# A change to a kernel

A Trainium2 kernel in Tile. Each change is traced through the code before it is run; then its result is given, and at the end why.

## The reference

~~~python
import numpy as np
import jax
import jax.numpy as jnp
def _softmax(x, axis=-1):
    return jax.nn.softmax(x, axis=axis)
def _gelu(x):
    return jax.nn.gelu(x, approximate=True)
def _silu(x):
    return jax.nn.silu(x)
def _sigmoid(x):
    return jax.nn.sigmoid(x)
def _layernorm(x, axis=-1, eps=1e-5):
    m = jnp.mean(x, axis=axis, keepdims=True)
    v = jnp.var(x, axis=axis, keepdims=True)
    return (x - m) / jnp.sqrt(v + eps)
def _scatter_add(tgt, idx, src, axis=0):
    return tgt.at[idx].add(src)
def _segment_sum(src, seg, n):
    return jax.ops.segment_sum(src, seg, n)
kernel_name = 'mk_adj_preln_d2_adj_512_f8782f'
def setup_inputs(seed: int = 0):
    np.random.seed(seed)
    _w = jnp.asarray
    def _rec_inputs():
        import jax
        import jax.numpy as jnp
        _gk = jax.random.key(seed)
        x = -0.0005207 + 1.001 * jax.random.normal(jax.random.fold_in(_gk, 1), (4096, 512), jnp.float32)
        _a = jax.random.bernoulli(jax.random.fold_in(_gk, 2), 0.000976562, (4096, 4096))
        _a = jnp.logical_or(_a, jnp.swapaxes(_a, -1, -2))
        _a = jnp.logical_or(_a, jnp.eye(4096, dtype=bool))
        adj = _a.astype(jnp.int32)
        return x, adj
    x, adj = _rec_inputs()
    def _L0_gnn_setup():
        import jax, jax.numpy as jnp
        import numpy as np
        N = 4096
        IN_FEAT = 512
        EMBED = 512
        HEADS = 8
        HEAD_DIM = EMBED // HEADS
        SCALING = HEAD_DIM ** (-0.5)
        key = jax.random.key(seed)
        ks = jax.random.split(key, 7)
        x = jax.random.normal(ks[0], (N, IN_FEAT), dtype=jnp.float32)
        adj = jax.random.randint(ks[1], (N, N), 0, 2, dtype=jnp.int32)
        s = 0.04
        WQ = jax.random.normal(ks[2], (EMBED, IN_FEAT), dtype=jnp.float32) * s
        WK = jax.random.normal(ks[3], (EMBED, IN_FEAT), dtype=jnp.float32) * s
        WV = jax.random.normal(ks[4], (EMBED, IN_FEAT), dtype=jnp.float32) * s
        we = jax.random.normal(ks[5], (1, HEAD_DIM), dtype=jnp.float32) * 0.1
        be = jnp.zeros((1,), dtype=jnp.float32)
        return {'x': x, 'adj': adj, 'WQ': WQ, 'WK': WK, 'WV': WV, 'we': we, 'be': be}
    _L0_gnn_all = _L0_gnn_setup()
    _L0_gnn_in = {k: v for k, v in _L0_gnn_all.items() if k in ('WQ', 'WK', 'WV', 'we', 'be', )}
    del _L0_gnn_all
    def _L1_gnn_setup():
        import jax, jax.numpy as jnp
        import numpy as np
        N, D_IN, D_OUT = (8192, 512, 512)
        key = jax.random.key(seed)
        ks = jax.random.split(key, 8)
        scale_in = 1.0 / np.sqrt(D_IN)
        scale_cat = 1.0 / np.sqrt(2 * D_OUT)
        return {'x': jax.random.normal(ks[0], (N, D_IN), dtype=jnp.float32), 'adj': jax.random.randint(ks[1], (N, N), 0, 2, dtype=jnp.int32), 'W_self': jax.random.uniform(ks[2], (D_IN, D_OUT), jnp.float32, -scale_in, scale_in), 'b_self': jax.random.uniform(ks[3], (D_OUT,), jnp.float32, -scale_in, scale_in), 'W_nb': jax.random.uniform(ks[4], (D_IN, D_OUT), jnp.float32, -scale_in, scale_in), 'b_nb': jax.random.uniform(ks[5], (D_OUT,), jnp.float32, -scale_in, scale_in), 'W_comb': jax.random.uniform(ks[6], (2 * D_OUT, D_OUT), jnp.float32, -scale_cat, scale_cat), 'b_comb': jax.random.uniform(ks[7], (D_OUT,), jnp.float32, -scale_cat, scale_cat)}
    _L1_gnn_all = _L1_gnn_setup()
    _L1_gnn_in = {k: v for k, v in _L1_gnn_all.items() if k in ('W_self', 'b_self', 'W_nb', 'b_nb', 'W_comb', 'b_comb', )}
    del _L1_gnn_all
    return {
        "x": x,
        "adj": adj,
        "L0_gnn_WQ": _L0_gnn_in["WQ"],
        "L0_gnn_WK": _L0_gnn_in["WK"],
        "L0_gnn_WV": _L0_gnn_in["WV"],
        "L0_gnn_we": _L0_gnn_in["we"],
        "L0_gnn_be": _L0_gnn_in["be"],
        "L1_gnn_W_self": _L1_gnn_in["W_self"],
        "L1_gnn_b_self": _L1_gnn_in["b_self"],
        "L1_gnn_W_nb": _L1_gnn_in["W_nb"],
        "L1_gnn_b_nb": _L1_gnn_in["b_nb"],
        "L1_gnn_W_comb": _L1_gnn_in["W_comb"],
        "L1_gnn_b_comb": _L1_gnn_in["b_comb"],
    }
def reference(x, adj, L0_gnn_WQ, L0_gnn_WK, L0_gnn_WV, L0_gnn_we, L0_gnn_be, L1_gnn_W_self, L1_gnn_b_self, L1_gnn_W_nb, L1_gnn_b_nb, L1_gnn_W_comb, L1_gnn_b_comb):
    import jax
    import jax.numpy as jnp
    def _L0_gnn_ref(x, adj, WQ, WK, WV, we, be):
        import jax, jax.numpy as jnp
        import numpy as np
        N = 4096
        IN_FEAT = 512
        EMBED = 512
        HEADS = 8
        HEAD_DIM = EMBED // HEADS
        SCALING = HEAD_DIM ** (-0.5)
        n = x.shape[0]
        Q = (x @ WQ.T).reshape(n, HEADS, HEAD_DIM).transpose(1, 0, 2)
        K = (x @ WK.T).reshape(n, HEADS, HEAD_DIM).transpose(1, 0, 2)
        V = (x @ WV.T).reshape(n, HEADS, HEAD_DIM).transpose(1, 0, 2)
        energy = Q @ we.T + be
        attn = jnp.einsum('hqd,hkd->hqk', Q, K) * SCALING + energy
        attn = attn + jnp.where(adj > 0, 0.0, -jnp.inf)
        attn = jax.nn.softmax(attn, axis=-1)
        hard = (attn == jnp.max(attn, axis=-1, keepdims=True)).astype(jnp.float32) / HEADS
        out = jnp.einsum('hqk,hkd->hqd', hard, V)
        return out.transpose(1, 0, 2).reshape(n, EMBED)
    def _L1_gnn_ref(x, adj, W_self, b_self, W_nb, b_nb, W_comb, b_comb):
        import jax, jax.numpy as jnp
        import numpy as np
        N, D_IN, D_OUT = (8192, 512, 512)
        mask = (adj > 0).astype(x.dtype)
        deg = jnp.sum(mask, axis=1, keepdims=True)
        agg = mask @ x / jnp.maximum(deg, 1.0)
        self_f = x @ W_self + b_self
        nb_f = agg @ W_nb + b_nb
        combined = jnp.concatenate([self_f, nb_f], axis=-1)
        out = combined @ W_comb + b_comb
        return jax.nn.relu(out)
    h = jnp.maximum(_layernorm(x, axis=-1), 0.0)
    x = x + _L0_gnn_ref(h, adj, L0_gnn_WQ, L0_gnn_WK, L0_gnn_WV, L0_gnn_we, L0_gnn_be)
    h = jnp.maximum(_layernorm(x, axis=-1), 0.0)
    x = x + _L1_gnn_ref(h, adj, L1_gnn_W_self, L1_gnn_b_self, L1_gnn_W_nb, L1_gnn_b_nb, L1_gnn_W_comb, L1_gnn_b_comb)
    return x
_drawn_inputs = setup_inputs
def setup_inputs(seed=0):
    import zlib
    import numpy as np
    out = dict(_drawn_inputs(seed))
    spreads = {}
    factors = {'L1_gnn_b_self': 8.0, 'L1_gnn_b_nb': 7.842, 'L1_gnn_b_comb': 4.748}
    for name, (base, spread) in spreads.items():
        noise = np.random.default_rng([zlib.crc32(name.encode()), seed]).standard_normal(out[name].shape)
        drawn = base * np.exp(spread * noise) if base else spread * noise
        out[name] = jnp.asarray(drawn.astype(out[name].dtype))
    for name, factor in factors.items():
        out[name] = (out[name] * factor).astype(out[name].dtype)
    return out
~~~

## The kernel

This version passes the check below. Parts that the changes do not touch are left out, as marked.

~~~python
from contextlib import ExitStack
import concourse.bass as bass
import concourse.tile as tile
from concourse import mybir
from concourse.bass import ds, ts
from concourse.masks import make_identity
from concourse._compat import with_exitstack
F32 = mybir.dt.float32
BF16 = mybir.dt.bfloat16
I32 = mybir.dt.int32
AF = mybir.ActivationFunctionType
ALU = mybir.AluOpType
AX = mybir.AxisListType
PSUM = bass.MemoryType.PSUM
DRAM = bass.MemoryType.DRAM
P = 128
D = 512
NC = D // P
H = 8
HD = D // H
# ... lines 21 to 25 left out
    st = pool.tile([P, n, 6], F32, tag="ln_st", name="ln_st")
# ... lines 27 to 69 left out
):
    nc = tc.nc
    N = x.shape[0]
    KT = N // P
    TB = 4
# ... lines 75 to 81 left out
    QCH = 1024
    dram = ctx.enter_context(tc.tile_pool(name="dram", bufs=1, space=DRAM))
# ... lines 84 to 94 left out
    with ExitStack() as l0:
# ... lines 96 to 99 left out
        with ExitStack() as pa:
            wp = pa.enter_context(tc.tile_pool(name="w", bufs=1))
            ap = pa.enter_context(tc.tile_pool(name="a", bufs=2))
            pst = pa.enter_context(tc.tile_pool(name="pst", bufs=2, space=PSUM))
            psm = pa.enter_context(tc.tile_pool(name="psm", bufs=4, space=PSUM))
# ... lines 105 to 126 left out
            for b in range(NB):
# ... lines 128 to 140 left out
                for w_s, isq in ((wq_s, True), (wk_s, False)):
                    for e in range(NC):
                        pm = psm.tile([P, TB * P], F32, tag="pm", name="pm")
# ... lines 144 to 166 left out
                for t in range(TB):
                    pm = psm.tile([P, H, HD], F32, tag="pm", name="pv")
# ... lines 169 to 196 left out
        with ExitStack() as pb:
            bp = pb.enter_context(tc.tile_pool(name="b", bufs=2))
            b3 = pb.enter_context(tc.tile_pool(name="b3", bufs=3))
# ... lines 200 to 202 left out
            def load_tile(g, qt):
# ... lines 204 to 208 left out
                for j in range(N // QCH):
                    at = b3.tile([P, QCH], I32, tag="adj", name="adj")
# ... lines 211 to 235 left out
            def scores(u, j):
                g, qt, pr = u["at"]
                for s in range(2):
                    pss = ps_s.tile([P, CH], F32, tag=f"ps{s}", name=f"ps{s}")
                    u["ps"][s] = pss
                    nc.tensor.matmul(
                        pss,
                        u["qT"][s * HD : (s + 1) * HD, pr, :],
                        kT[s * HD : (s + 1) * HD, pr, ts(j, CH)],
                        start=True,
                        stop=True,
                    )
                for s in range(2):
                    h = 4 * g + 2 * pr + s
                    nc.scalar.activation(
                        u["S"][s][:, ts(j, CH)],
                        u["ps"][s],
                        AF.Identity,
                        bias=e_all[:, qt, h : h + 1],
                        scale=HD**-0.5,
                    )
# ... lines 257 to 283 left out
            def values(u, k, hT):
                g, qt, pr = u["at"]
# ... lines 286 to 314 left out
            for ti in range(len(tiles) + 1):
                for pr in range(2):
# ... lines 317 to 347 left out
                    if prev is not None:
                        values(prev, NK - 1, hT)
                        pg, pqt, ppr = prev["at"]
# ... lines 351 to 364 left out
    with ExitStack() as l1:
# ... lines 366 to 372 left out
        with ExitStack() as pf:
            fp = pf.enter_context(tc.tile_pool(name="fold", bufs=1))
            pst = pf.enter_context(tc.tile_pool(name="pst1", bufs=2, space=PSUM))
            psm = pf.enter_context(tc.tile_pool(name="psm1", bufs=4, space=PSUM))
            wS = fp.tile([P, NC, D], F32, tag="wS", name="wS")
            wN = fp.tile([P, NC, D], F32, tag="wN", name="wN")
            bb = fp.tile([P, D], F32, tag="bb", name="bb")
            nc.sync.dma_start(bb, bcomb.rearrange("(o d) -> o d", o=1).to_broadcast([P, D]))
            with tc.tile_pool(name="foldtmp", bufs=1) as ft:
                for k, (wT, bias, dst) in enumerate(((wselfT, bself, wS), (wnbT, bnb, wN))):
# ... lines 383 to 391 left out
                    for i in range(NC):
                        pm = psm.tile([P, D], F32, tag="pm", name="pmw")
# ... lines 394 to 399 left out
                    pm = psm.tile([P, D], F32, tag="pm", name="pmb")
# ... lines 401 to 406 left out
            for qt in range(KT):
# ... lines 408 to 416 left out
                pg = psm.tile([P, D], F32, tag="pm", name="pg")
                pr_ = psm.tile([P, D], F32, tag="pm", name="pr")
# ... lines 419 to 423 left out
                split3(nc, fq, pg, Gs[:, qt, 0, :], Gs[:, qt, 1, :], Gs[:, qt, 2, :], [P, D])
                nc.vector.tensor_tensor(R[:, qt, :], pr_, bb, ALU.add)
        with ExitStack() as pc:
            cp = pc.enter_context(tc.tile_pool(name="c", bufs=3))
            psc = pc.enter_context(tc.tile_pool(name="psc", bufs=2, space=PSUM))
            for qt in range(KT):
                mT = cp.tile([P, KT, P], BF16, tag="mT1", name="mT1")
                nc.sync.dma_start(mT, mT_d[qt])
                x1 = cp.tile([P, D], F32, tag="x1", name="x1")
                nc.sync.dma_start(x1, x1_d[ts(qt, P), :])
# ... lines 434 to 440 left out
                y = cp.tile([P, D], F32, tag="y", name="y")
                nc.vector.scalar_tensor_tensor(
                    y, pa_, rdeg[:, qt : qt + 1], R[:, qt, :], ALU.mult, ALU.add
                )
                nc.vector.scalar_tensor_tensor(y, y, 0.0, x1, ALU.max, ALU.add)
                nc.gpsimd.dma_start(out[ts(qt, P), :], y)
SEG = 256
NPL = 4096 // SEG
# ... lines 449 to 457 left out
M_X = ROW
ROWX = ROW + D
VKX = D + ROWX
CAPS = (24, 15, 14, 13, 12, 12, 12, 11, 11, 11, 10, 10, 10, 10, 9, 9,
        9, 9, 9, 8, 8, 8, 8, 8, 7, 7, 7, 7, 6, 6, 6, 5)
# ... lines 463 to 469 stand in the diff
def stats_of(nc, pool, x, mv):
    st = pool.tile([P, 6], F32, tag="st_s", name="st_s")
    nc.vector.bn_stats(st, x)
    nc.vector.bn_aggr(mv, st)
def newton(nc, pool, v, r, n, steps):
    c = pool.tile([P, n], F32, tag="nw_c", name="nw_c")
    for _ in range(steps):
        nc.vector.tensor_tensor(c, r, r, ALU.mult)
        nc.vector.tensor_tensor(c, c, v, ALU.mult)
        nc.vector.tensor_scalar(c, c, -0.5, 1.5, ALU.mult, ALU.add)
        nc.vector.tensor_tensor(r, r, c, ALU.mult)
@with_exitstack
def sparse_path(
    ctx, tc, x, adj, wqT, wkT, wvT, we, be, wselfT, bself, wnbT, bnb, wcomb, bcomb, out
):
    nc = tc.nc
    N = x.shape[0]
    KT = N // P
    TB = 2
    NB = KT // TB
    dram = ctx.enter_context(tc.tile_pool(name="sdram", bufs=1, space=DRAM))
    K_d = dram.tile([N + P, VKX], F32, tag="K_d", name="K_d")
    G_d = dram.tile([N + P, D], F32, tag="G_d", name="G_d")
    W_d = dram.tile([N, SEG], F32, tag="W_d", name="W_d")
    X1_d = dram.tile([N, 2, D], F32, tag="X1_d", name="X1_d")
    cp = ctx.enter_context(tc.tile_pool(name="sconst", bufs=1))
    ident = cp.tile([P, P], F32, tag="sid", name="sid")
    make_identity(nc, ident)
    identb = cp.tile([P, P], BF16, tag="sidb", name="sidb")
    beb = cp.tile([P, 1], F32, tag="sbe", name="sbe")
    hio = cp.tile([P, H], F32, tag="hio", name="hio")
    nc.gpsimd.iota(hio, [[1, H]], base=0, channel_multiplier=0, allow_small_or_imprecise_dtypes=True)
    ones = cp.tile([P, P], F32, tag="s1", name="s1")
    nc.vector.memset(ones, 1.0)
    flags = cp.tile([P, KT], F32, tag="flags", name="flags")
    nc.vector.memset(flags, 0.0)
    nfl = [0]
    def flag_col():
        nfl[0] += 1
        return flags[:, nfl[0] - 1 : nfl[0]]
    perm = cp.tile([P, KT], I32, tag="perm", name="perm")
    sidx = cp.tile([P, KT, LIST], I32, tag="sidx", name="sidx")
    smeta = cp.tile([P, KT, 8], F32, tag="smeta", name="smeta")
    cnts = cp.tile([P, KT], F32, tag="cnts", name="cnts")
    bb = cp.tile([P, D], F32, tag="sbb", name="sbb")
    wp = ctx.enter_context(tc.tile_pool(name="sw", bufs=1))
# ... lines 516 to 527 stand in the diff
        nc.sync.dma_start(t, w.rearrange("(c p) f -> p c f", p=P))
        ws[name] = t
    def project(dst, h, w):
        for c in range(NC):
            nc.tensor.matmul(dst, h[:, c, :], w[:, c, :], start=(c == 0), stop=(c == NC - 1))
    with ExitStack() as pa:
        pa.enter_context(tc.manual_schedule())
        lp = pa.enter_context(tc.tile_pool(name="sl", bufs=1))
        li = pa.enter_context(ExitStack())
        ap = li.enter_context(tc.tile_pool(name="sa", bufs=2))
        l3 = pa.enter_context(ExitStack())
        a3 = l3.enter_context(tc.tile_pool(name="sa3", bufs=4))
        pst = pa.enter_context(tc.tile_pool(name="spst", bufs=2, space=PSUM))
        psm = pa.enter_context(tc.tile_pool(name="spsm", bufs=4, space=PSUM))
        psw = pa.enter_context(tc.tile_pool(name="spsw", bufs=2, space=PSUM))
        XB = 4
        st = [dict() for _ in range(KT)]
# ... lines 545 to 548 left out
        def load_adj(t):
            halves = []
            for j in range(2):
                k = (2 * t + j) % 7
# ... lines 553 to 559 stand in the diff
        def no_self(t):
            j, c = divmod(t * P, N // 2)
            blk = st[t]["adj"][j][:, c : c + P]
            st[t]["own"] = ap.tile([P, P], I32, tag="own", name="own", bufs=3)
# ... lines 564 to 567 left out
            nc.gpsimd.affine_select(
                out=blk, in_=blk, pattern=[[1, P]], compare_op=ALU.not_equal, fill=0,
# ... lines 570 to 572 left out
        bcs = [cp.tile([P, NC], F32, tag=f"bc{k}", name="bc") for k in range(2)]
# ... lines 574 to 584 left out
        for s in range(NPL):
            nc.vector.tensor_scalar(planes[:, s, :], ident, float(2 ** (s + 8)), None, ALU.mult)
        meta = lp.tile([P, KT, META], F32, tag="meta", name="meta")
        nc.gpsimd.memset(meta, 0.0)
        jrow = lp.tile([P, SEG], BF16, tag="jrow", name="jrow")
        nc.gpsimd.iota(jrow, [[1, SEG]], base=0, channel_multiplier=0, allow_small_or_imprecise_dtypes=True)
# ... lines 591 to 655 left out
        def stats(t):
# ... lines 657 to 699 left out
            pv = ps.tile([P, D], F32, tag="pm", name="pv")
# ... lines 701 to 703 left out
            vs = pool.tile([P, D], F32, tag="gs", name="vs")
# ... lines 705 to 788 left out
        def on(step, t, *args):
            if 0 <= t < KT:
                step(t, *args)
# ... lines 792 to 803 left out
        for t in range(KT):
            on(load_x, t + 2 * XB)
            on(load_adj, t + 2)
# ... lines 807 to 810 left out
            on(no_self, t + 1)
            on(masks, t, 0)
            on(turned_copy, t)
            on(masks, t, 1)
            on(of_self, t)
            on(norm, t + 1)
            on(keys_out, t - 1)
            if t - 1 in EARLY_V:
                values_out(t - 1, st[t - 1]["pv"], ap, nc.gpsimd)
            on(words_out, t - 2)
            on(pack, t - 1)
            on(keys, t)
            if t in EARLY_V:
                st[t]["pv"] = values(t, psm)
            on(turned, t + 1)
# ... lines 826 to 829 left out
            on(words_top, t - 2)
            on(stats, t + 2 * XB - 1)
            if t % XB == 0 and t + XB < KT:
                deviations(t + XB)
            if t - 1 in BATCHES[1:]:
                if decoding:
                    decode_some(99)
                k = BATCHES.index(t - 1)
                decoding = decode(BATCHES[k - 1], BATCHES[k] - BATCHES[k - 1])
            if decoding:
                decode_some(2 if t < 28 else 4)
        load_w("wq", wqT, "w_a")
        for b in range(4):
            n = (KT - FROM_X) * P // 4
# ... lines 844 to 854 stand in the diff
            for t in late_v[:n]:
                values_out(t, values(t, psm), fo, nc.scalar)
            del late_v[:n]
        rk = pa.enter_context(tc.tile_pool(name="srk", bufs=1))
# ... lines 859 to 862 left out
        rank = rk.tile([P, KT], I32, tag="rank", name="rank")
        nc.vector.tensor_scalar(rank, degc, float(BINS - 1), None, ALU.min)
# ... lines 865 to 873 left out
        pts = [psm.tile([P, HF], F32, tag="pm", name="r_pt") for k in range(2)]
        for k in range(2):
            nc.tensor.matmul(pts[k], onesb, ohf[:, ts(k, HF)], start=True, stop=True)
            nc.scalar.copy(tot[:, ts(k, HF)], pts[k])
        pps = [psm.tile([P, HF], F32, tag="pm", name="r_pp") for k in range(2)]
# ... lines 879 to 886 left out
        nc.vector.tensor_tensor_scan(
            acc[:, 1:], one[:, 1:], tot[:, : BINS * KT - 1], 0.0, ALU.mult, ALU.add
# ... lines 889 to 891 left out
        more_values(4)
        nc.vector.tensor_tensor(acc, acc, ohf, ALU.mult)
        nc.vector.tensor_reduce(
            degc, acc.rearrange("p (b t) -> p t b", b=BINS), AX.X, ALU.add
        )
        nc.vector.tensor_copy(rank, degc)
        ri = rk.tile([P, 2, KT], I32, tag="r_i", name="r_i")
# ... lines 899 to 917 left out
        nc.vector.tensor_tensor(
            tk[:, :, 1, :], ohr, pio[:, 0:KT].unsqueeze(2).to_broadcast([P, KT, KT]), ALU.mult
        )
        pp = psm.tile([P, 2, KT], F32, tag="pm", name="r_pm")
        for t in range(KT):
# ... lines 923 to 929 stand in the diff
        decode_some(99)
        p0 = rk.tile([P, KT], F32, tag="r_p0", name="r_p0")
        nc.vector.tensor_copy(p0, pp[:, 0, :])
        nc.vector.scalar_tensor_tensor(perm, pp[:, 1, :], float(P), p0, ALU.mult, ALU.add)
    with ExitStack() as pb:
        gp = pb.enter_context(tc.tile_pool(name="sg", bufs=4))
        bp = pb.enter_context(tc.tile_pool(name="sb", bufs=2))
        xp = pb.enter_context(tc.tile_pool(name="sbx", bufs=8))
        psq = pb.enter_context(tc.tile_pool(name="spsq", bufs=2, space=PSUM))
        pst = pb.enter_context(tc.tile_pool(name="spst2", bufs=2, space=PSUM))
        psm = pb.enter_context(tc.tile_pool(name="spsm2", bufs=3, space=PSUM))
        psk = pb.enter_context(tc.tile_pool(name="spsk", bufs=1, space=PSUM))
        pb.enter_context(tc.manual_schedule())
        def gather(dst, src, idx, at=0):
            last[0] = nc.gpsimd.indirect_dma_start(
                out=dst, out_offset=None, in_=src,
                in_offset=bass.IndirectOffsetOnAxis(ap=idx, axis=0), element_offset=at,
            )
            if at:
                beyond.append(last[0])
# ... lines 950 to 952 left out
        def put_rows(dst, r, src):
            if puts and puts[-1] is last[0]:
                nc.gpsimd.memset(gap, 0.0)
            new = nc.gpsimd.indirect_dma_start(
                out=dst, out_offset=bass.IndirectOffsetOnAxis(ap=perm[:, r : r + 1], axis=0),
                in_=src, in_offset=None,
            )
            for old in puts:
                tc.declare_no_dep(new.ins, old.ins, reason="disjoint rows")
            puts.append(new)
            last[0] = new
        puts, last = [], [None]
        gap = cp.tile([P, 1], F32, tag="gap", name="gap")
        def transposed(src):
            pt = pst.tile([P, NC, P], F32, tag="tr", name="tr")
            for c in range(NC):
                nc.tensor.transpose(pt[:, c, :], src[:, ts(c, P)], ident)
            return pt
# ... lines 971 to 977 stand in the diff
                st[r]["own"] = own
            else:
                km = xp.tile([P, ROWX], F32, tag="km", name="km", bufs=8)
                gather(km, K_d[:, :], perm[:, r : r + 1], D)
# ... lines 982 to 984 left out
        def query_norm(r):
            s = st[r]
            nc.scalar.copy(smeta[:, r, :], s["km"][:, D + M_DEG : D + M_DEG + 8])
            s["hq"] = bp.tile([P, D], F32, tag="hn", name="hq")
            nc.scalar.activation(
                s["hq"], s["xg"], AF.Relu, bias=smeta[:, r, M_LN + 1 - M_DEG : M_LN + 2 - M_DEG],
                scale=smeta[:, r, M_LN - M_DEG : M_LN + 1 - M_DEG],
# ... lines 992 to 994 left out
        def query_copy(r):
            s = st[r]
            s["hqT"] = bp.tile([P, NC, P], F32, tag="hqT", name="hqT")
            nc.scalar.copy(s["hqT"], s["hqp"])
        def query(r):
            s = st[r]
            s["q"] = psq.tile([P, D], F32, tag="q", name="q")
            project(s["q"], s["hqT"], ws["wq"])
        def key_gathers(r):
            S = CAPS[r]
            tiles = [(st[r]["km"][:, 0:D].unsqueeze(1), 0, 1)]
            todo = []
            for g0 in range(1, S, GRP):
                g = min(GRP, S - g0)
                if r in fused:
                    kv = big[:, ds(others(r) + (g0 - 1) * 2 * D, g * 2 * D)].rearrange(
                        "p (g d) -> p g d", d=2 * D
                    )
                    for i in range(g):
                        todo.append((kv[:, i, :], K_d[:, :], sidx[:, r, g0 + i : g0 + i + 1]))
                    tiles.append((kv[:, :, D:], g0, g))
                    continue
                kg = gp.tile([P, GRP, D], F32, tag="kg", name="kg")
                for i in range(g):
                    todo.append((kg[:, i, :], K_d[:, :], sidx[:, r, g0 + i : g0 + i + 1], D))
                tiles.append((kg[:, :g, :], g0, g))
            st[r]["kg"] = tiles
            return todo
        def value_gathers(r):
            s = st[r]
            s["o"] = xp.tile([P, D], F32, tag="o", name="o", bufs=3)
            return [(s["o"][:, ts(h, HD)], V_h, s["vi"][:, h : h + 1]) for h in range(H)]
        V_h = K_d.rearrange("n (a d) -> (n a) d", d=HD)
        def own_values(r):
            s = st[r]
            s["o"] = xp.tile([P, D], F32, tag="o", name="o", bufs=3)
            if r in wide:
# ... lines 1032 to 1038 stand in the diff
                pr = bp.tile([P, GRP, D], F32, tag="pr", name="pr", bufs=1)
                nc.vector.tensor_tensor(
                    pr[:, :g, :], s["q"].unsqueeze(1).to_broadcast([P, g, D]), kk, ALU.mult
                )
                nc.vector.tensor_reduce(
# ... lines 1044 to 1049 stand in the diff
            S = CAPS[r]
            sc = s["sc"]
            idf = s["km"][:, D : D + LIST]
            pen = s["km"][:, D + M_PEN : D + M_PEN + LIST]
            nc.vector.tensor_tensor(
                sc[:, :S, :], sc[:, :S, :], pen[:, :S].unsqueeze(2).to_broadcast([P, S, H]),
                ALU.add,
            )
            m = bp.tile([P, H], F32, tag="m", name="m")
            nc.vector.tensor_reduce(
                m, sc[:, :S, :].rearrange("p s h -> p h s"), AX.X, ALU.max
            )
            nc.vector.tensor_tensor(
                sc[:, :S, :], sc[:, :S, :], m.unsqueeze(1).to_broadcast([P, S, H]), ALU.subtract
            )
            scf = sc[:, :S, :].rearrange("p s h -> p (s h)")
            if r in fused:
                best = psk.tile([P, LISTV, H], F32, tag="best", name="best")[:, :S, :]
                bf = best.rearrange("p s h -> p (s h)")
                nc.vector.tensor_scalar(bf, scf, TIE, None, ALU.is_ge)
                for k in range(1, S):
                    nc.vector.copy_predicated(
                        s["o"].rearrange("p (h d) -> p h d", h=H),
                        best[:, k, :].bitcast(I32).unsqueeze(2).to_broadcast([P, H, HD]),
                        big[:, ds(others(r) + (k - 1) * 2 * D, D)].rearrange(
                            "p (h d) -> p h d", h=H
                        ),
                    )
                nc.vector.tensor_reduce(cnts[:, r : r + 1], bf, AX.X, ALU.add)
                return
            nc.vector.tensor_scalar(scf, scf, TIE, None, ALU.is_ge)
            nc.vector.tensor_reduce(cnts[:, r : r + 1], scf, AX.X, ALU.add)
            nc.vector.tensor_tensor(
                sc[:, :S, :], sc[:, :S, :], idf[:, :S].unsqueeze(2).to_broadcast([P, S, H]),
                ALU.mult,
            )
            win = bp.tile([P, H], F32, tag="win", name="win")
            nc.vector.tensor_reduce(
                win, sc[:, :S, :].rearrange("p s h -> p h s"), AX.X, ALU.add
            )
            nc.vector.tensor_scalar(win, win, float(N - 1), float(VKX // HD), ALU.min, ALU.mult)
# ... lines 1091 to 1093 left out
        def layer1_stats(r):
# ... lines 1095 to 1099 left out
            stats_of(nc, bp, xo, mv)
            v = bp.tile([P, 1], F32, tag="v1", name="v1")
            nc.vector.tensor_scalar(v, mv[:, 1:2], EPS, None, ALU.add)
            rs = bp.tile([P, 1], F32, tag="rs1", name="rs1")
            nc.scalar.activation(rs, v, AF.Sqrt)
            s.update(xo=xo, mv=mv, v=v, rs=rs)
        def layer1_norm(r):
# ... lines 1107 to 1109 left out
            newton(nc, bp, v, rs, 1, 1)
            nb = bp.tile([P, 1], F32, tag="nb1", name="nb1")
            nc.vector.scalar_tensor_tensor(nb, mv[:, 0:1], -1.0, rs, ALU.mult, ALU.mult)
            hn = bp.tile([P, D], F32, tag="hn1", name="hn1", bufs=3)
            nc.scalar.activation(hn, xo, AF.Relu, bias=nb, scale=rs)
            s["hn"] = hn
        def layer1_turn(r):
            st[r]["hnp"] = transposed(st[r]["hn"])
        def layer1_copy(r):
            s = st[r]
            s["hT1"] = bp.tile([P, NC, P], F32, tag="hT1", name="hT1")
            nc.scalar.copy(s["hT1"], s["hnp"])
        def layer1(r):
            s = st[r]
            for k, w in (("pg", wN), ("pr", wS)):
                s[k] = psm.tile([P, D], F32, tag="pm", name=k)
                project(s[k], s["hT1"], w)
        def layer1_move(r):
            s = st[r]
            s["gs"] = bp.tile([P, D], F32, tag="gs", name="gs")
            nc.scalar.copy(s["gs"], s["pg"])
        def layer1_out(r):
            s = st[r]
            own = bp.tile([P, D], F32, tag="own", name="own")
            nc.vector.scalar_tensor_tensor(
                own, s["pg"], smeta[:, r, M_RD + 1 - M_DEG : M_RD + 2 - M_DEG], bb,
                ALU.mult, ALU.add,
            )
            nc.vector.tensor_tensor(own, s["pr"], own, ALU.add)
            nc.sync.dma_start(X1_d[ts(r, P), 1, :], own)
# ... lines 1140 to 1154 stand in the diff
                for c in range(NC):
                    nc.vector.tensor_copy(
                        fb[:, ts(c, P)], bcs[k][:, c : c + 1].to_broadcast([P, P])
# ... lines 1158 to 1185 stand in the diff
        def dense_turn(wg):
            wT = wp.tile([P, 2, DENSE, P], I32, tag="w_a", name="wT")
            for a in range(0, DENSE, 2):
                pt = pst.tile([P, NC, P], F32, tag="tr", name="tr")
                for h in range(2):
                    for b in range(2):
                        nc.tensor.transpose(pt[:, 2 * h + b, :], wg[:, a + b, ts(h, P)], ident)
                nc.vector.tensor_copy(
                    wT[:, :, a : a + 2, :], pt.rearrange("p (h b) q -> p h b q", h=2)
                )
            return wT
        fused, apart = list(range(VTILE, KT)), list(range(VTILE))
        turns = apart[:FIRST]
        left, last_tiles, m = apart[FIRST:], fused[-3:], KT - FIRST - 3
        n = m - len(left)
        for k in range(m):
            f = (k + 1) * n // m
            turns.append(fused[f - 1] if f > k * n // m else left.pop(0))
        turns += last_tiles
# ... lines 1205 to 1211 stand in the diff
        ready, tail = [], []
        for r in turns:
            p = pos[r]
            if r in fused:
                ready.append((p + 1, p, r))
            else:
                v = p + 3 if p + 2 > FIRST and turns[p + 2] in apart else p + 2
                plan["value"][r] = v
                ready.append((v + 1, p, r))
        i = 0
        while ready:
            ripe = sorted(e for e in ready if e[0] <= i)
            for e in ripe[: 2 if i >= KT - 4 else 1]:
                ready.remove(e)
# ... lines 1226 to 1232 stand in the diff
                    tail.append(r)
            i += 1
        def on(step, i):
            if 0 <= i < KT:
                return step(turns[i])
            return []
        def late(step, kind, i):
            out_ = []
            for r in turns:
# ... lines 1242 to 1260 stand in the diff
                    for g in q[:n]:
                        gather(*g)
                    del q[:n]
            on(rows, i + 5)
# ... lines 1265 to 1348 stand in the diff
        psd = pd.enter_context(tc.tile_pool(name="spsd", bufs=1, space=PSUM))
        order = pd.enter_context(ExitStack())
        order.enter_context(tc.manual_schedule())
        dacc = [psd.tile([P, D], F32, tag=f"da{r}", name="da") for r in range(DENSE)]
        masks, keys = {}, {}
        def dense_mask(s):
            mk = gp.tile([P, 2, DENSE, P], F32, tag="mk", name="mk")
            nc.vector.tensor_scalar(
                mk.rearrange("p h b q -> p (h b q)").bitcast(I32),
                wT.rearrange("p h b q -> p (h b q)"), 22 - s, 0x40000000,
# ... lines 1359 to 1361 left out
        def dense_keys(s):
            gk = gp.tile([P, 2, D], F32, tag="gk", name="gk")
            nc.scalar.dma_start(
                gk, G_d[ds(s * SEG, SEG), :].rearrange("(h p) f -> p h f", p=P)
            )
            keys[s] = gk
        def dense_sum(s):
            todo = [(h, r) for h in range(2) for r in range(DENSE)]
            if s == NPL - 1:
                todo.sort(key=lambda hr: hr[1])
            for h, r in todo:
                nc.tensor.matmul(
# ... lines 1374 to 1388 stand in the diff
            nc.vector.scalar_tensor_tensor(y, y, 0.0, x1, ALU.max, ALU.add)
            done.append((r, y))
        def put():
            put_rows(out[:, :], *done.pop(0))
        def total(g, n):
            acc = dp.tile([P, D], F32, tag="acc", name="acc", bufs=2)
            nc.vector.tensor_reduce(
                acc, g[:, 0:n, :].rearrange("p n f -> p f n"), AX.X, ALU.add
            )
            return acc
        def halved(g, n):
            while n > 1:
# ... lines 1401 to 1406 left out
        half = cp.tile([P, DENSE], F32, tag="half", name="half")
        nc.vector.tensor_scalar(half, smeta[:, 0:DENSE, M_RD - M_DEG], 0.5, None, ALU.mult)
        done = []
        puts.clear()
# ... lines 1411 to 1417 left out
        calls = 0
        pace = 11
        x1s = {}
        for r in range(DENSE, KT):
            n = CAPS[r] - 1
# ... lines 1423 to 1429 stand in the diff
                put()
            acc = (total if r < KT - 1 else halved)(gg, n)
            finish(r, acc, smeta[:, r, M_RD - M_DEG : M_RD + 1 - M_DEG], x1s.pop(r))
            calls += n + 1
            while s < NPL and calls >= pace * (s - 2):
# ... lines 1435 to 1437 left out
        while done:
            put()
        for k in range(DENSE):
            finish(k, dacc[k], half[:, k : k + 1], x1s.pop(k))
            put()
        order.close()
    return nc.values_load(fi[0:1, 0:1], min_val=0, max_val=P)
def kernel_body(tc, *args):
    left = sparse_path(tc, *args)
    with tc.If(left > 0):
        general_path(tc, *args)
def program(arrays):
# ... lines 1450 to 1455 left out
    args.append(
# ... lines 1457 to 1478 left out
~~~

## The check

Each version is built for the chip and then run in the instruction-level simulator with its race detector on. The run must end, and the outputs must be finite and agree with the reference within bounds. A version can fail by a data race, a semaphore race, a deadlock, NaN or inf, wrong values, a read of memory that it has not written, or a refusal by the build. The simulator fills memory that was never written with NaN and refuses most reads of bytes that still belong to an earlier tile. Tile gives a tile its slot at its first write; tiles of one tag take their slots in the order in which the code first writes them, while other ready work may be reordered; a deadlock over slots is found when the kernel is built. The race detector takes semaphore waits and drains, with what follows from them, as order. Queue order serves between TensorE's matmuls and transposes, except in the row-tile case below; on another engine it does not order a compute instruction's write after an earlier compute instruction's read, whatever the distance. It also counts as data races, when nothing orders them, two engines on one PSUM bank and 32-partition quadrant, reads included; two matmuls from different row tiles of one tiling mode into one bank and quadrant; and two Pool instructions in which different Q7 cores both read or both write the same 16 partitions, the cores being counted from each operand's start partition. A wait on an engine's compute instruction covers its earlier compute instructions. Most reads of SBUF or PSUM bytes last written under another tensor's name are refused, padding included.

## Change 1, to the kernel above

~~~diff
--- before.py
+++ after.py
@@ -463,7 +463,7 @@
 GRP = 4
 VTILE = 16
 LISTV = CAPS[VTILE]
-FIRST = 7
+FIRST = 4
 GMAX = 10
 DENSE = 8
 MAGIC = 0x5F3759DF
@@ -516,12 +516,33 @@
     EARLY_V = list(range(1, KT - 1, 2))
     late_v = [t for t in range(KT) if t not in EARLY_V]
     RING = 3
-    room = wp.tile([P, KT * D], F32, tag="hT_R", name="hTall")
+    SOON = 5
+    room = wp.tile([P, KT * D], F32, tag="hT_R", name="room")
+    HALF_R = KT * D // 2
     def hT(t):
-        k = RING + late_v0.index(t) if t in late_v0 else EARLY_V.index(t) % RING
-        return room[:, ts(k, D)].rearrange("p (c q) -> p c q", q=P)
+        if t in EARLY_V:
+            at = EARLY_V.index(t) % RING * D
+        else:
+            k = late_v0.index(t)
+            at = (RING + k) * D if k < SOON else HALF_R + (k - SOON) * D
+        return room[:, at : at + D].rearrange("p (c q) -> p c q", q=P)
     late_v0 = list(late_v)
-    spare = room[:, (RING + len(late_v)) * D :]
+    END_R = HALF_R + (len(late_v) - SOON) * D
+    spare = [
+        room[:, at : at + N // 2]
+        for at in (HALF_R - N, HALF_R - N // 2, END_R)
+    ]
+    assert (RING + SOON) * D <= HALF_R - N and END_R + N // 2 <= KT * D
+    F = room[:, 0:HALF_R].rearrange("p (c f) -> p c f", f=D)
+    def load_fold(k):
+        nc.sync.dma_start(
+            F[:, ds(2 * k * NC, NC), :],
+            (wselfT, wnbT)[k].rearrange("(c p) f -> p c f", p=P),
+        )
+        nc.sync.dma_start(
+            F[:, ds((2 * k + 1) * NC, NC), :],
+            wcomb[ts(k, D), :].rearrange("(c p) f -> p c f", p=P),
+        )
     ws = {}
     def load_w(name, w, tag):
         t = wp.tile([P, NC, D], F32, tag=tag, name=name)
@@ -553,7 +574,7 @@
                 if k < 4:
                     at = a3.tile([P, N // 2], I32, tag="adjt", name="adjt")
                 else:
-                    at = spare[:, ts(k - 4, N // 2)].bitcast(I32)
+                    at = spare[k - 4].bitcast(I32)
                 nc.sync.dma_start(at, adj[ts(t, P), ts(j, N // 2)])
                 halves.append(at)
             st[t]["adj"] = halves
@@ -844,11 +865,12 @@
             nc.sync.dma_start(
                 K_d[ds(FROM_X * P + b * n, n), D + M_X : VKX], x[ds(FROM_X * P + b * n, n), :]
             )
-        for t in late_v[6:]:
+        for t in late_v[SOON:]:
             nc.sync.dma_start(K_d[ts(t, P), 0:D], zero)
         nc.sync.dma_start(bb, bcomb.rearrange("(o d) -> o d", o=1).to_broadcast([P, D]))
         for b, bias in zip(bcs, (bself, bnb)):
             nc.sync.dma_start(b, bias.rearrange("(c p) -> p c", p=P))
+        load_fold(1)
         l3.close()
         fo = pa.enter_context(tc.tile_pool(name="sfo", bufs=3))
         def more_values(n):
@@ -923,7 +945,7 @@
             nc.tensor.matmul(
                 pp, ohp[:, t, :], tk[:, t], start=(t == 0), stop=(t == KT - 1)
             )
-        more_values(2)
+        more_values(SOON - 4)
         decode_some(99)
         words_top(KT - 1)
         decoding = decode(BATCHES[-2], KT - BATCHES[-2])
@@ -971,7 +993,7 @@
         st = [dict() for _ in range(KT)]
         def rows(r):
             if r in wide:
-                k = OWNS - 1 - fused.index(r) % OWNS
+                k = wide.index(r) % OWNS
                 own = big[:, OWN0 + k * VKX : OWN0 + (k + 1) * VKX]
                 gather(own, K_d[:, :], perm[:, r : r + 1])
                 km = own[:, D:VKX]
@@ -1032,7 +1054,7 @@
                 nc.scalar.copy(s["o"], s["own"][:, 0:D])
             else:
                 gather(s["o"], K_d[:, :], perm[:, r : r + 1])
-        def scores(r):
+        def scores(r, within):
             s = st[r]
             sc = bp.tile([P, LIST, H], F32, tag="sc", name="sc", bufs=1)
             for kk, g0, g in s["kg"]:
@@ -1044,6 +1066,9 @@
                     sc[:, g0 : g0 + g, :],
                     pr[:, :g, :].rearrange("p g (h d) -> p g h d", h=H), AX.X, ALU.add,
                 )
+                if g0:
+                    within()
+                    within = lambda: None
             s["sc"] = sc
         def winners(r):
             s = st[r]
@@ -1140,15 +1165,6 @@
         def scatter(r):
             put_rows(G_d[:, :], r, st[r]["gs"])
             st[r] = None
-        def load_fold():
-            for k, wT in enumerate((wselfT, wnbT)):
-                nc.sync.dma_start(
-                    F[:, ds(2 * k * NC, NC), :], wT.rearrange("(c p) f -> p c f", p=P)
-                )
-                nc.sync.dma_start(
-                    F[:, ds((2 * k + 1) * NC, NC), :],
-                    wcomb[ts(k, D), :].rearrange("(c p) f -> p c f", p=P),
-                )
         def load_bias():
             for k in range(2):
                 fb = bp.tile([P, D], F32, tag="own", name="fb")
@@ -1158,28 +1174,27 @@
                     )
                 fbs.append(fb)
         fbs = []
-        folded = []
-        def fold(*parts):
-            for k, i, pm in folded:
-                if i < NC:
-                    nc.scalar.copy((wS, wN)[k][:, i, :], pm)
-                else:
-                    nc.vector.tensor_tensor(bb, pm, bb, ALU.add)
-            folded.clear()
-            for k, i in parts:
-                pm = psm.tile([P, D], F32, tag="pm", name="pmw")
-                if i < NC:
-                    left = F[:, ds(2 * k * NC, NC), ts(i, P)]
-                else:
-                    left = fbs[k].rearrange("p (c q) -> p c q", q=P)
-                project(pm, left, F[:, ds((2 * k + 1) * NC, NC), :])
-                folded.append((k, i, pm))
+        biased = []
+        def fold(k, i):
+            pm = psm.tile([P, D], F32, tag="pm", name="pmw")
+            if i < NC:
+                left = F[:, ds(2 * k * NC, NC), ts(i, P)]
+            else:
+                left = fbs[k].rearrange("p (c q) -> p c q", q=P)
+            project(pm, left, F[:, ds((2 * k + 1) * NC, NC), :])
+            if i < NC:
+                nc.scalar.copy((wS, wN)[k][:, i, :], pm)
+            else:
+                biased.append(pm)
+        def fold_bias():
+            for pm in biased:
+                nc.vector.tensor_tensor(bb, pm, bb, ALU.add)
         between = {
-            2: [(0, 0), (0, 1), (0, 2)], 3: [(0, 3), (1, 0), (1, 1)],
-            4: [(1, 2), (1, 3), (0, NC)], 5: [(1, NC)], 6: [],
+            1: [(1, i) for i in range(NC)], 2: [(0, i) for i in range(NC)],
+            3: [(1, NC), (0, NC)],
         }
         def dense_words():
-            wg = bp.tile([P, DENSE, SEG], F32, tag="pr", name="wg", bufs=1)
+            wg = gp.tile([P, DENSE, SEG], F32, tag="kg", name="wg")
             for r in range(DENSE):
                 gather(wg[:, r, :], W_d[:, :], perm[:, r : r + 1])
             return wg
@@ -1205,7 +1220,8 @@
         pos = {r: p for p, r in enumerate(turns)}
         OWN0 = (LISTV - 1) * 2 * D
         OWNS = (KT * D - OWN0) // VKX
-        wide = [r for r in fused if r not in last_tiles]
+        wide = [r for r in fused if r not in last_tiles and pos[r] > 7]
+        big = room
         def others(r):
             return (CAPS[KT - 5] - 1) * 2 * D if r >= KT - 4 and r % 2 == 0 else 0
         plan = {k: {} for k in ("value", "stats", "turn", "layer1", "move")}
@@ -1226,7 +1242,7 @@
                 r = e[2]
                 plan["stats"][r] = i
                 plan["turn"][r] = t = i if i >= KT - 2 else i + 1
-                if t + 1 < KT:
+                if t + 1 < KT - 1:
                     plan["layer1"][r] = t + 1
                     plan["move"][r] = t + 2
                 else:
@@ -1242,19 +1258,29 @@
                 if plan[kind].get(r) == i:
                     out_ += step(r) or []
             return out_
-        big = None
-        for i in range(-5, KT + 1):
+        def tail_turn(r):
+            k = tail.index(r)
+            at = HALF_R + TAIL0 + k * D
+            st[r]["hT1"] = room[:, at : at + D].rearrange("p (c q) -> p c q", q=P)
+            nc.scalar.copy(st[r]["hT1"], st[r]["hnp"])
+        def tail_product(r):
+            s = st[r]
+            s["pg"] = psm.tile([P, D], F32, tag="pm", name="pg")
+            project(s["pg"], s["hT1"], wN)
+        def tail_move(r):
+            s = st[r]
+            s["gs"] = gsl[tail.index(r) // GRP][:, tail.index(r) % GRP]
+            nc.scalar.copy(s["gs"], s["pg"])
+            put_rows(G_d[:, :], r, s["gs"])
+        TAIL0 = KT * D // 2 - len(tail) * D
+        for i in range(-5, KT):
+            if i == -3:
+                load_fold(0)
+            if i == 0:
+                load_bias()
             if i == 1:
-                big = wp.tile([P, KT * D], F32, tag="hT_R", name="big")
-                F = big[:, 0 : 4 * NC * D].rearrange("p (c f) -> p c f", f=D)
-                load_fold()
-                load_bias()
-            if i == 3:
                 wS = wp.tile([P, NC, D], F32, tag="w_b", name="swS")
                 wN = bp.tile([P, NC, D], F32, tag="swN", name="swN", bufs=1)
-            if i == KT:
-                late(layer1_stats, "stats", i)
-                late(layer1_norm, "stats", i)
             a, b = on(key_gathers, i), late(value_gathers, "value", i)
             while a or b:
                 for q, n in ((a, max(1, round(len(a) / max(1, len(b))))), (b, 1)):
@@ -1265,84 +1291,86 @@
             late(layer1_move, "move", i)
             on(query_copy, i + 2)
             late(layer1_copy, "layer1", i)
-            if 0 <= i < KT and turns[i] in fused:
+            if i == KT - 1:
+                for r in turns:
+                    if plan["move"].get(r) == i:
+                        st[r]["pg"] = st[r]["gs"]
+            early = [r for r in tail if plan["turn"][r] == i - 1]
+            for r in early:
+                tail_turn(r)
+            if i >= 0 and turns[i] in fused:
                 own_values(turns[i])
-            if i == max(between):
-                fold()
-            late(layer1_out, "move", i)
-            if i < KT:
-                late(layer1_stats, "stats", i)
-                if i >= KT - 2:
-                    late(layer1_norm, "stats", i)
+            late(layer1_stats, "stats", i)
+            if i >= KT - 2:
+                late(layer1_norm, "stats", i)
             on(query_norm, i + 4)
             on(query, i + 1)
-            if between.get(i):
-                fold(*between[i])
+            for part in between.get(i, ()):
+                fold(*part)
             late(layer1, "layer1", i)
+            for r in early:
+                tail_product(r)
             if i in (-1, 0):
-                n = 5 if i < 0 else KT
+                n = 6 if i < 0 else KT
                 for t in late_v[:n]:
                     w = values_out(t, values(t, psm), bp, nc.sync)
                     for g in beyond:
                         tc.declare_no_dep(w.ins, g.ins, reason="other columns")
                     written.append(w)
                 del late_v[:n]
-            on(scores, i)
+            if i == max(between) + 1:
+                fold_bias()
+            if i >= 0:
+                scores(turns[i], lambda: late(layer1_out, "move", i))
             late(scatter, "move", i)
+            if i == KT - 2:
+                wg = dense_words()
+                gsl = [gp.tile([P, GRP, D], F32, tag="kg", name="gs") for _ in range(2)]
             on(winners, i)
             if i < KT - 2:
                 late(layer1_norm, "stats", i)
             on(query_turn, i + 3)
-            if i < KT:
-                late(layer1_turn, "turn", i)
+            late(layer1_turn, "turn", i)
+            for r in early:
+                tail_move(r)
             on(lists, i + 4)
-        hTs = gp.tile([P, GRP, NC, P], F32, tag="kg", name="hTs")
-        gss = gp.tile([P, GRP, D], F32, tag="kg", name="gss")
-        for k, r in enumerate(tail):
-            s = st[r]
+        late(layer1_stats, "stats", KT)
+        late(layer1_norm, "stats", KT)
+        for r in tail:
+            if plan["turn"][r] < KT - 1:
+                continue
             if plan["turn"][r] == KT:
                 layer1_turn(r)
-            s["hT1"] = hTs[:, k]
-            nc.scalar.copy(s["hT1"], s["hnp"])
-            s["pg"] = psm.tile([P, D], F32, tag="pm", name="pg")
-            project(s["pg"], s["hT1"], wN)
-            if k == 1:
-                wg = dense_words()
-            s["gs"] = gss[:, k]
-            nc.scalar.copy(s["gs"], s["pg"])
-            put_rows(G_d[:, :], r, s["gs"])
-        for k, r in enumerate(tail):
+            tail_turn(r)
+            tail_product(r)
+            tail_move(r)
+        over = bp.tile([P, KT], F32, tag="over", name="over", bufs=1)
+        r = 0
+        while r < KT:
+            e = r
+            while e < KT and CAPS[e] == CAPS[r]:
+                e += 1
+            nc.vector.tensor_scalar(
+                over[:, r:e], smeta[:, r:e, 0], float(CAPS[r] - 1), 256.0, ALU.is_gt, ALU.mult
+            )
+            r = e
+        nc.vector.tensor_scalar(cnts, cnts, float(H), 256.0, ALU.not_equal, ALU.mult)
+        nc.vector.tensor_tensor(over, over, cnts, ALU.max)
+        nc.vector.tensor_tensor(over, over, flags, ALU.max)
+        fm = bp.tile([P, 1], F32, tag="fm", name="fm", bufs=1)
+        nc.vector.tensor_reduce(fm, over, AX.X, ALU.max)
+        nc.vector.tensor_scalar(fm, fm, 256.0, None, ALU.is_ge)
+        fps = psk.tile([P, LISTV, H], F32, tag="best", name="fps")[0:1, 0, 0:1]
+        nc.tensor.matmul(fps, fm, ones[:, 0:1], start=True, stop=True)
+        fi = cp.tile([1, 1], I32, tag="fi", name="fi")
+        nc.vector.tensor_copy(fi, fps)
+        wT = dense_turn(wg)
+        for r in tail:
             s = st[r]
             s["pr"] = psm.tile([P, D], F32, tag="pm", name="pr")
             project(s["pr"], s["hT1"], wS)
-            if k == 0:
-                wT = dense_turn(wg)
             s["pg"] = s["gs"]
             layer1_out(r)
-    fl = ExitStack()
-    fp = fl.enter_context(tc.tile_pool(name="sfl", bufs=1))
-    over = fp.tile([P, KT], F32, tag="over", name="over")
-    r = 0
-    while r < KT:
-        e = r
-        while e < KT and CAPS[e] == CAPS[r]:
-            e += 1
-        nc.vector.tensor_scalar(
-            over[:, r:e], smeta[:, r:e, 0], float(CAPS[r] - 1), 256.0, ALU.is_gt, ALU.mult
-        )
-        r = e
-    nc.vector.tensor_scalar(cnts, cnts, float(H), 256.0, ALU.not_equal, ALU.mult)
-    nc.vector.tensor_tensor(over, over, cnts, ALU.max)
-    nc.vector.tensor_tensor(over, over, flags, ALU.max)
-    with tc.tile_pool(name="spsf", bufs=1, space=PSUM) as psf:
-        fm = fp.tile([P, 1], F32, tag="fm", name="fm")
-        nc.vector.tensor_reduce(fm, over, AX.X, ALU.max)
-        nc.vector.tensor_scalar(fm, fm, 256.0, None, ALU.is_ge)
-        fps = psf.tile([1, 1], F32, tag="fp", name="fp")
-        nc.tensor.matmul(fps, fm, ones[:, 0:1], start=True, stop=True)
-        fi = cp.tile([1, 1], I32, tag="fi", name="fi")
-        nc.vector.tensor_copy(fi, fps)
-    fl.close()
     with ExitStack() as pd:
         dp = pd.enter_context(tc.tile_pool(name="sd", bufs=4))
         gp = pd.enter_context(tc.tile_pool(name="sdg", bufs=3))
@@ -1374,15 +1402,10 @@
                     dacc[r], masks[s][:, h, r, :], keys[s][:, h, :],
                     start=(s == 0 and h == 0), stop=(s == NPL - 1 and h == 1),
                 )
-        x1r = wp.tile([P, KT * D], F32, tag="hT_R", name="x1r")
-        XS = KT // 2
         def load_x1(r):
-            k = x1n[0] % XS
-            x1n[0] += 1
-            x1 = x1r[:, ts(k, 2 * D)].rearrange("p (a f) -> p a f", a=2)
+            x1 = dp.tile([P, 2, D], F32, tag="x1", name="x1", bufs=DENSE + 5)
             nc.sync.dma_start(x1, X1_d[ts(r, P), :, :])
             return x1
-        x1n = [0]
         def finish(r, acc, by, x1):
             x1, y = x1[:, 0, :], x1[:, 1, :]
             nc.vector.scalar_tensor_tensor(y, acc, by, y, ALU.mult, ALU.add)
@@ -1423,7 +1446,7 @@
             for q in [*range(r, min(r + 4, KT)), *(range(DENSE) if r == KT - 1 else ())]:
                 if q not in x1s:
                     x1s[q] = load_x1(q)
-            gg = gp.tile([P, GMAX, D], F32, tag="gg", name="gg", bufs=3)
+            gg = room[:, ds(r % 3 * GMAX * D, GMAX * D)].rearrange("p (n f) -> p n f", f=D)
             for i in range(n):
                 gather(gg[:, i, :], G_d[:, :], sidx[:, r, i + 1 : i + 2])
             if len(done) > 1:
~~~

### Trace

1. Hunks in order.
- `FIRST` 7→4: turn order.
- `room` (tag `hT_R`, 16384 floats) takes a new `hT` map; `spare` becomes three pieces; `F` sits in its lower half; `load_fold(k)`.
- `load_adj` uses `spare[k - 4]`.
- `late_v[SOON:]` zeroed; `load_fold(1)` moved before `l3.close()`; `more_values(SOON - 4)`.
- `rows`: own slot is `wide.index(r) % OWNS`.
- `scores` takes `within`.
- `fold` copies at once; `fold_bias`; `between` is 1..3; `wg` under tag `kg`.
- `wide` gains `pos[r] > 7`; `big = room`; `layer1` bound is KT-1.
- `tail_turn`, `tail_product`, `tail_move`; loop ends at KT-1.
- Flag computation moves inside `pb`, with `fps` in tag `best`.
- `load_x1` gets its own tiles; `gg` lives in `room`.

2. `room` in phase a. KT=32, `EARLY_V` has 15 entries, `late_v` 17. `HALF_R` = 8192, `END_R` = 8192+12·512 = 14336. The spares start at 4096, 6144 and 14336, each 2048 long, ending at 16384. Ring and SOON take 8·512 = 4096. Both halves of the assert hold. Late entries 0..4 lie at 1536..4096, entries 5..16 at 8192..14336.

3. Does `load_fold` overwrite a live hT? `load_fold(1)` writes chunks 8..15, floats 4096..8192, which are the first two spares; their mask reads precede it in code and are tracked. `load_fold(0)` at i=-3 writes 0..4096. The first five late tiles are consumed by `more_values(4)` and `more_values(1)`, so they are done. The other 12 are read at i=-1 and 0, in the upper half.

4. Turn order. `apart` = 0..15, `left` = 4..15 (12), m = 32-4-3 = 25, n = 13. k=0 gives tile 4; k=1, f=26//25=1, gives 16; k=2 gives 5; k=3, f=2, gives 17. It alternates down to k=23 (312//25=12, tile 27) and k=24 (13, tile 28). Positions: 16 at 5, 17 at 7, 18 at 9, …, 27 at 27, 28 at 28, then 29, 30, 31.

5. `wide` = fused, not in the last three, pos>7. Tiles 16 and 17 drop out, leaving 18..28, 11 entries. `rows(r)` for these runs at i = pos-5 ≥ 4 (first pos is 9), after the values reads of i=0. The exclusion of tiles 16 and 17 closes against `if r in wide ... else gather`.

6. Own slot geometry. `OWN0` = (9-1)·1024 = 8192, as `CAPS[16]` = 9. `VKX` = D+ROWX = 2D+ROW. ROW's definition is left out, but `km[:, D + M_DEG ...]` places metadata after D keys and `V_h` splits a K_d row into units of 64, so VKX is a multiple of 64 above 1536. The metadata holds LIST ids, LIST penalties and 8 more; with 24-long lists that fits 64, giving VKX=1600 and OWNS = 8192//1600 = 5. Slots start at 8192, 9792, 11392, 12992, 14592.

7. Ring lifetime. Scheduling `ready` by hand: i=3,4,5 take tiles 0,1,2; i=6 takes pos 3, i=7 pos 5, i=8 pos 4, i=9 pos 7. A wide tile at pos p gets stats at p+2, except pos 27 at 28 and pos 28 at 29. A slot is rewritten five wide tiles later, at i = pos+5 generally, and for tile 28 (over tile 23 at pos 19) at i=23 against stats at 21. The ring itself holds.

8. Do the own slots stay clear of the key and value lists in `big`? For most fused tiles `others(r)` = 0 and the list ends at or below (9-1)·1024 = 8192, outside the slots. For r ≥ 28 and even, `others` = (CAPS[27]-1)·1024 = 6·1024 = 6144. Tile 28 has CAPS 6, five neighbours, so its gathers write 6144..11264. That covers slot 0 (8192..9792) and most of slot 1.

9. Which slot has tile 28? `wide.index(28)` = 10, 10 % 5 = 0: slot 0. The old formula gave 5-1-(12 % 5) = 2, start 11392, just past 11264. The new one lands inside.

10. Order at tile 28. `rows(28)` fills slot 0 at i=23; `query_norm` reads it at i=24. At i=28 `key_gathers` puts neighbours 1..5 into 6144..11264, over that slot; Tile orders this after the earlier reads, so there is no race. Later in the same iteration `own_values` does `nc.scalar.copy(s["o"], s["own"][:, 0:D])`, which now reads 8192..8704, the third neighbour's value row. `scores` reads the self key from 8704..9216, the third neighbour's key. `winners` reads `pen` from bytes of the fourth neighbour. The x part of the own row, at 9280..9792, also holds neighbour data when `layer1_stats` forms x1 at i=29 (its lines are left out, but `s["xg"]` is the row's x in `query_norm`). All of this is same-tensor, written and finite.

11. Could `cnts` trigger `general_path` and hide it? The counter checks for H winners. Penalties are now ordinary unequal value numbers, so the self score and the third neighbour's score, equal before the penalty, separate; a count of 8 remains typical. Tile 28's flag inputs `smeta` were copied at i=24, before the overwrite. TIE is not printed, so a chance tie cannot be ruled out, only judged rare over 1024 row-head pairs.

12. Remaining places. Tail: tiles at positions 26, 28, 29, 30, 31; `TAIL0` = 8192-2560, floats 13824..16384. First use is i=31, after stats of every wide tile. Lists of tiles 29..31 end at 11264, clear of it. `wg` is 8·256 = 2048 floats, the same size as a `kg` tile of 4·512; `kg` has four buffers, with `wg` and two `gs` taken. In `pb`, PSUM counts 2+2+3+1 = 8 banks, `fps` reusing `best` of `psk`. `gg` uses r%3·5120, at most 15360 floats, and the tail's `hT1` reads precede it under the same name, so they are tracked. The moved `within` fires once after the first group with g0>0. `fold_bias` at i=4 comes before the first `layer1_out`: tile 0 has stats 3, turn 4, move 6.

13. Forecast: the build and ordering look sound, and the certain fault is the slot number of tile 28, whose own row is replaced by its gathered neighbours before it is used. 128 output rows should be finite and wrong, with x itself replaced, and rows that gather from them are disturbed as well. The remaining doubt is a larger unseen ROW or a rare tie that sends the run to the fallback.

Verdict before the run: it gives wrong values (chance of passing: 12 in 100).

### Result

The version gave wrong values.

~~~text
output 0 (4096, 512): relative error 1.760e-01 (under 2e-2 is asked for); farthest at (2542, 119): 0.09624578058719635 for 4.9127984046936035
~~~

## Trying a fix

Steps 8 to 10 found it: tile 28's slot 0 lies under its own gathered list. The relative error 1.760e-01 fits 128 of 4096 rows being wholly wrong, and 0.096 against 4.91 at (2542, 119) fits a lost x. Tiles 27 and 28 both need slots above float 11264.

~~~diff
--- before.py
+++ after.py
@@ -994,5 +994,5 @@
         def rows(r):
             if r in wide:
-                k = wide.index(r) % OWNS
+                k = OWNS - 1 - fused.index(r) % OWNS
                 own = big[:, OWN0 + k * VKX : OWN0 + (k + 1) * VKX]
                 gather(own, K_d[:, :], perm[:, r : r + 1])
~~~

With the likely `OWNS` of 5, tile 28 takes slot 2, from 11392, and tile 27, whose stats at i=28 follow `key_gathers(28)`, takes slot 3. Both clear 11264. Slots still repeat every five wide tiles, after their stats. The tail's region from 13824 is first written at i=31, after tile 28's stats at 29. The other moves in `room` recount cleanly; a fault hidden behind these 128 rows is the remaining risk. Chance of passing: 88 in 100.

The patched version passed the check.

The pass confirms that the restored slot formula removes the overwrite. The patched version was not run on a chip. The patch cures the fault and adds no order. It gives up one line, the change's slot numbering; the rest of the change stands. The need of tile 27 rests on the left-out lines of `layer1_stats`, and no run tested it alone. No other printed place needs mending.

## Why change 1 failed

The deciding rule is the code's own address arithmetic: two views of one buffer may overlap when the second is written only after the last read of the first. Tile keeps the accesses in program order, so it preserves the loss as well. Before the change, `OWNS - 1 - fused.index(r) % OWNS` put tile 28 past the end of its own list. A chip would lose the same row, since the overwrite is in the program's order (not run).

The trace in hindsight. The forecast was right, and steps 8 to 10 decided it. Step 6 rested on the unprinted `ROW`: `VKX` = 1600 was inferred. The patched version's pass supports `OWNS` = 5. With 4, the restored formula would put tile 27 in slot 0, under the list that tile 28 gathers at i=28, likely before tile 27's x is read. Step 10's x read rested on left-out lines; the error size is in keeping with it but does not prove it. Step 11's doubt about a fallback is settled: wrong values reached the output.

To carry over. When a change renumbers slots in a buffer shared with variable-length lists, compute both byte ranges for the tiles with a shifted list (here r ≥ 28 and even), and check whether that slot, or an earlier tile's slot, is still read after the list is gathered.
